# A change to a kernel

A Trainium2 kernel in raw Bass. Each change is traced through the code before it is run; then its result is given, and at the end why.

## The inputs

From the reference program:

~~~python
kernel_name = 'mk_pixart_resid_d1_seqx_r2_c351b1'
~~~

The reference program's inputs, by name, type and shape:

~~~text
x: float32 [8, 512, 512]
ctx_1024: float32 [8, 512, 512]
condB_pt: float32 [8]
_lenS2: int32 [8]
L0_xcond_W_a: float32 [512, 512]
L0_xcond_W_c: float32 [512, 1024]
L0_ffn_slot_init: float32 [64, 512]
L0_ffn_w1: float32 [1024, 256]
L0_ffn_b1: float32 [256]
L0_ffn_w2: float32 [256, 64]
L0_ffn_b2: float32 [64]
L0_ffn_tau: float32 [1]
L0_ffn_Wih: float32 [1536, 512]
L0_ffn_Whh: float32 [1536, 512]
L0_ffn_bih: float32 [1536]
L0_ffn_bhh: float32 [1536]
L0_ffn_wq: float32 [512, 128]
L0_ffn_bq: float32 [128]
L0_ffn_wk: float32 [512, 128]
L0_ffn_bk: float32 [128]
L0_ffn_wv: float32 [512, 512]
L0_ffn_bv: float32 [512]
L0_ffn_ln_g: float32 [512]
L0_ffn_ln_b: float32 [512]
L0_ffn_wvp: float32 [512, 512]
L0_ffn_bvp: float32 [512]
L0_ffn_wo: float32 [512, 512]
L0_ffn_bo: float32 [512]
~~~

## The kernel

This version passes the check below. Parts that the changes do not touch are left out, as marked.

~~~python
from contextlib import ExitStack
import concourse.bass as bass
from concourse import mybir
import numpy as np
F32, F32R, I32 = mybir.dt.float32, mybir.dt.float32r, mybir.dt.int32
ALU, ACT, AX = mybir.AluOpType, mybir.ActivationFunctionType, mybir.AxisListType
P = 128
NB, T, D = 8, 512, 512
KC = D // P
TPB = T // P
NT = NB * TPB
NPAIR = NB // 2
NS, TOPK = 64, 8
DQ, DH = D // 4, D // 2
HC = DH // P
GC = 3 * KC
REACH = 16.0
DEV = 128.0
WIN = 34
UNI, WS = WIN, WIN + 2
WG = 3
NG = -(-NB // WG)
# ... lines 23 to 30 stand in the diff
    return not is_int(v) or lo <= v < hi
def wait(eng, sem, value):
    if not is_int(value) or value > 0:
        eng.wait_ge(sem, value)
def wait_apart(eng, sem, value, aside):
    wait(eng, sem, value)
    if not is_int(value):
        eng.sem_inc(aside, 1)
def program(nc, d):
    ctx = ExitStack()
    ctx.enter_context(nc.allow_non_contiguous_dma(reason="a few hundred window positions, once"))
# ... lines 42 to 45 left out
    def place(name, shape, dt, where):
        size = int(np.prod(shape[1:])) * 4
        at = cursor[where]
        cursor[where] = -(-(at + size) // 32) * 32
        return nc.alloc_sbuf_tensor_at(name, shape, dt, offset=at)
# ... lines 51 to 65 stand in the diff
    region("b1", cursor["x"])
    WihT = place("WihT", [P, KC, 3 * D], F32, "b1")
    Wv = place("Wv", [P, KC, D], F32, "b1")
    Wq = place("Wq", [P, KC, DQ], F32, "b1")
# ... lines 70 to 74 left out
    xhT_hi = place("xhT_hi", [P, 2 * KC, T], F32R, "a2")
    xhT_lo = place("xhT_lo", [P, 2 * KC, T], F32R, "a2")
    region("early", a2_start)
    Wc2_raw = place("Wc2_raw", [P, KC, D], F32, "early")
    w1_raw = place("w1_raw", [P, KC, DH], F32, "early")
    w1b = place("w1b", [P, KC, DH], F32, "early")
# ... lines 81 to 94 stand in the diff
    xs = place("xs", [P, D], F32, "a2")
    h1T = place("h1T", [P, HC, T], F32, "a2")
    region("early2", cursor["a2"] - HC * T * 4)
    EW_hi = nc.alloc_sbuf_tensor_at("EW_hi", [WP, NG, D], F32R, offset=cursor["early2"] - NG * D * 4)
# ... lines 99 to 108 left out
    sc = place("sc", [P, NPAIR, P], F32, "b2")
    at = place("at", [P, NPAIR, P], F32, "b2")
    atT = place("atT", [P, NPAIR, P], F32, "b2")
    yn = place("yn", [P, 2, D], F32, "b2")
# ... lines 113 to 118 stand in the diff
    siT = place("siT", [P, KC, SLOTS], F32, "keep")
    ghT = place("ghT", [P, GC, NS], F32, "keep")
    Wp = place("Wp", [P, KC, D], F32, "keep")
    ident = place("ident", [P, P], F32, "keep")
    ones = place("ones", [P, P], F32, "keep")
    A2 = place("A2", [P, TPB, 2 * NS], F32, "keep")
    slotT = place("slotT", [P, KC, NS], F32, "keep")
# ... lines 126 to 132 stand in the diff
    neghalf, half = small("neghalf", 1), small("halfmask", 2)
    st1, mr1, ve1, nm1 = small("st1", 6), small("mr1", 2), small("ve1", 1), small("nm1", 1)
    st2, mr2, ve2 = small("st2", 6), small("mr2", 2), small("ve2", 1)
    negmax, e, esum, erec = small("negmax", 1), small("e", WS), small("esum", 1), small("erec", 1)
    stack = small("stack", WP)
# ... lines 138 to 147 stand in the diff
    lrow = early("lrow", TPB)
    pw, wast, wsi, wsf, widx = (early(n, NG, t) for n, t in
# ... lines 150 to 170 stand in the diff
    def S(name):
        if name not in sems:
            sems[name] = ctx.enter_context(nc.semaphore("s_" + name))
        return sems[name]
    def bc(ap, n, axis):
        shape = list(ap.shape)
        return ap.unsqueeze(axis).broadcast_to(shape[:axis] + [n] + shape[axis:])
    def mm3(pe, out, w_hi, w_lo, m_hi, m_lo, start, stop):
        pe.matmul(out, w_hi, m_hi, start=start, stop=False)
        pe.matmul(out, w_lo, m_hi, start=False, stop=False)
        return pe.matmul(out, w_hi, m_lo, start=False, stop=stop)
    x_v = d["x"].rearrange("(t p) n -> p t n", p=P)
    o_v = d["out"].rearrange("(t p) n -> p t n", p=P)
    def chunks(name, lo=0, n=KC):
        return d[name][lo * P:(lo + n) * P, :].rearrange("(c p) n -> p c n", p=P)
# ... lines 186 to 188 left out
        for dst, src in ((geo[0:WP, :], d["geo"]), (jrow[:, :], d["jrow"]), (prow[:, :], d["p"]),
                         (leni[:, :], d["len"])):
# ... lines 191 to 242 left out
    def _(pool):
# ... lines 244 to 247 left out
        pool.memset(A2[:, :, :], 0.0).then_inc(S("const"), 1)
        pool.wait_ge(S("zero"), 2)
        pool.affine_select(out=ident[:, :], in_=ident[:, :], compare_op=ALU.not_equal, fill=1.0, base=0,
                           pattern=[[-1, P]], channel_multiplier=1).then_inc(S("ident"), 1)
        pool.affine_select(out=half[:, 0:1], in_=half[:, 0:1], compare_op=ALU.is_gt, fill=0.0, base=NS,
                           pattern=[[0, 1]], channel_multiplier=-1).then_inc(S("half"), 1)
        pool.affine_select(out=half[:, 1:2], in_=half[:, 1:2], compare_op=ALU.is_ge, fill=0.0, base=-NS,
                           pattern=[[0, 1]], channel_multiplier=1).then_inc(S("half"), 1)
        pool.wait_ge(S("rowi"), 1)
# ... lines 257 to 262 stand in the diff
            pool.tensor_scalar(ve1[:, :], mr1[:, 1:2], EPS, None, ALU.add).then_inc(S("ve1"), 1)
            wait_apart(pool, S("ve1"), t + 1, S("aside_pool"))
            pool.tensor_tensor(mr1[:, 1:2], ve1[:, :], neghalf[:, :], ALU.pow).then_inc(S("rs1"), 1)
# ... lines 266 to 287 stand in the diff
            step(0, j)
# ... lines 289 to 296 stand in the diff
            pool.tensor_tensor(gd[:, c % 2, :].rearrange("p (b s) -> p b s", b=NB), bc(slotT[:, c, :], NB, 1),
                               gn[:, c % 2, :].rearrange("p (b s) -> p b s", b=NB), ALU.subtract).then_inc(S("gd"), 1)
        for g in range(NPAIR):
            pool.wait_ge(S("agb"), g + 1)
            pool.tensor_scalar(veb[:, :], mrb[:, 1:2], EPS, None, ALU.add).then_inc(S("veb"), 1)
            pool.wait_ge(S("veb"), g + 1)
            pool.tensor_tensor(mrb[:, 1:2], veb[:, :], neghalf[:, :], ALU.pow).then_inc(S("rsb"), 1)
# ... lines 304 to 306 left out
        def alpha_tiles(g):
            for i in range(2 * TPB):
                wait_apart(pool, S("oc"), 2 * TPB * g + i - 3, S("aside_pool"))
                par, q = i // TPB, i % TPB
# ... lines 311 to 316 left out
    def _(v):
        count = {}
        def link(ins, name):
            count[name] = count.get(name, 0) + 1
            ins.then_inc(S(name), 1)
            v.wait_ge(S(name), count[name])
# ... lines 323 to 347 left out
        link(v.tensor_reduce(anyv[:, :], r3(vlo[:, :])[:, :, 0:WIN], AX.X, ALU.max), "win")
        link(v.tensor_scalar(madd[:, :], vlo[:, :], 1.0, MASKED, ALU.subtract, ALU.mult), "win")
        link(v.memset(r3(madd)[:, :, UNI:WS], -MASKED), "win")
# ... lines 351 to 366 stand in the diff
        v.wait_ge(S("encWT"), KC)
        v.wait_ge(S("gall"), 1)
# ... lines 369 to 378 left out
        for c in range(KC):
            v.wait_ge(S("g_mm"), c + 1)
            src = banks[4 + c][:, 0:NB * WS]
            link(v.tensor_copy(G_hi[:, c, :], src), "g")
            v.tensor_tensor(G_lo[:, c, :], src, G_hi[:, c, :].bitcast(F32), ALU.subtract).then_inc(S("g_lo"), 1)
        v.wait_ge(S("gw"), 1)
        link(v.tensor_scalar(gw[0:WP, :], gw[0:WP, :], geo[0:WP, 1:2], None, ALU.max), "rt")
        for g in range(NG):
            v.wait_ge(S("ew_mm"), g + 1)
# ... lines 388 to 426 stand in the diff
                v.tensor_scalar(den[:, :], SI[:, KC * NS:(KC + 1) * NS], 1e-8, None, ALU.add).then_inc(S("den"), 1)
                v.wait_ge(S("den"), b + 1)
                v.reciprocal(den[:, :], den[:, :]).then_inc(S("rden"), 1)
# ... lines 430 to 448 stand in the diff
                v.wait_ge(S("rc"), s + 1)
                wait(v, S("at"), s)
                st = stack[:, :].rearrange("p (a n) -> p a n", a=3)
                v.tensor_scalar(st[:, 0, :].bitcast(F32R), e[:, :], erec[:, :], None, ALU.mult).then_inc(S("eh"), 1)
                v.tensor_scalar(st[:, 2, :].bitcast(F32R), e[:, :], erec[:, :], None, ALU.mult)
# ... lines 454 to 459 stand in the diff
                wait(v, S("h"), s + 2)
                v.bn_stats(st1[:, :], xin[:, j2, :]).then_inc(S("st1"), 1)
                wait_apart(v, S("st1"), s + 3, S("aside_v"))
                v.bn_aggr(mr1[:, :], st1[:, :]).then_inc(S("ag1"), 1)
            if live(s + 1):
# ... lines 465 to 470 stand in the diff
                v.reciprocal(krec[:, :], ksum[:, :]).then_inc(S("kr"), 1)
                v.wait_ge(S("kr"), k + 1)
                wait(v, S("si"), k - TPB + 1)
                v.tensor_scalar(A2[:, j, bass.ds(par * NS, NS)], kept[:, :], krec[:, :], None, ALU.mult).then_inc(S("a2"), 1)
                v.wait_ge(S("mr2all"), k + 1)
# ... lines 476 to 491 stand in the diff
            v.bn_stats(st1[:, :], xin[:, t, :]).then_inc(S("st1"), 1)
            v.wait_ge(S("st1"), t + 1)
            v.bn_aggr(mr1[:, :], st1[:, :]).then_inc(S("ag1"), 1)
        low_h(0)
        for it in range(3):
# ... lines 497 to 501 left out
        for it in range(NB - 1, NB + 3):
# ... lines 503 to 535 left out
        for g in range(NPAIR):
# ... lines 537 to 542 left out
            wait(v, S("ytr"), g - 1)
            v.tensor_scalar(yn[:, g % 2, :], yb[:, :], mrb[:, 0:1], mrb[:, 1:2], ALU.subtract, ALU.mult).then_inc(S("yn"), 1)
            v.wait_ge(S("yn"), g + 1)
        with v.Fori(0, NPAIR) as g:
            for i in range(2 * TPB):
                t = 2 * TPB * g + i
                v.wait_ge(S("oc"), t + 1)
# ... lines 550 to 566 stand in the diff
        act.wait_ge(S("gexp"), 1)
        act.mul(gall[:, :], gall[:, :], 1.0 / T).then_inc(S("gall"), 1)
        for c in range(KC):
            act.wait_ge(S("wp_mm"), c + 1)
            act.copy(Wp[:, c, :], banks[c][:, :]).then_inc(S("wp"), 1)
        def high_h(t):
            act.wait_ge(S("t1"), t + 1)
            act.copy(hT_hi[:, :, :], trH[:, :].rearrange("p (c n) -> p c n", c=KC)).then_inc(S("hh"), 1)
        def step(it, j):
# ... lines 576 to 585 stand in the diff
                dst = slice((j - 2) % TPB * P, (j - 2) % TPB * P + P)
# ... lines 587 to 616 stand in the diff
        high_h(0)
        for it in range(3):
# ... lines 619 to 623 left out
        for it in range(NB - 1, NB + 3):
            for j in range(TPB):
                step(it, j)
        for c in range(KC):
# ... lines 628 to 633 left out
            act.activation(gn[:, w, :], gn[:, w, :], ACT.Tanh, bias=bih[:, 2 * KC + c:2 * KC + c + 1]).then_inc(S("gn"), 1)
        for n, (dst, bias) in enumerate(((qT, bq), (kT, bk))):
            act.wait_ge(S("qk"), n + 1)
            act.activation(dst[:, :], banks[n][:, :], ACT.Identity, bias=bias[:, :]).then_inc(S("qkT"), 1)
        act.wait_ge(S("smx"), 1)
        for g in range(NPAIR):
            act.activation(at[:, g, :], sc[:, g, :], ACT.Exp, bias=nmax4[:, g:g + 1],
                           accum_out=asum4[:, g:g + 1]).then_inc(S("sex"), 1)
# ... lines 642 to 648 stand in the diff
                act.activation(ynT[:, g % 2, c, :], banks[g % 2][:, c * P:(c + 1) * P], ACT.Identity,
                               bias=lnb[:, c:c + 1], scale=lng[:, c:c + 1]).then_inc(S("ynT"), 1)
            act.wait_ge(S("sv_mm"), g + 1)
# ... lines 652 to 657 stand in the diff
            pe.wait_ge(S(f"encw{g}"), 16)
        for c in range(KC):
            for g in range(NG):
                last = pe.transpose(banks[c][:, g * WP:(g + 1) * WP], encw[:, g, c * P:(c + 1) * P], ident[0:WP, 0:WP])
            last.then_inc(S("encT"), 1)
# ... lines 663 to 665 left out
        with pe.If(f > 0):
            pe.sem_inc(S("u_read"), 1)
            with pe.Fori(0, NB * KC) as i:
                pe.wait_ge(S("u_in"), 16 * i + 16)
                pe.wait_ge(S("u_out"), i + 1)
                for l in range(TPB):
                    last = pe.matmul(banks[7][:, 0:1], encf[:, l, :], gall[:, bass.ds(l * NB + i // KC, 1)],
                                     start=l == 0, stop=l == TPB - 1)
                last.then_inc(S("u_mm"), 1)
                pe.wait_ge(S("u_mm"), i + 1)
                pe.sem_inc(S("u_read"), 1)
# ... lines 677 to 682 stand in the diff
                                 start=k == 0, stop=k == KC - 1)
            last.then_inc(S("g_mm"), 1)
        pe.wait_ge(S("in_wc1"), 16)
        for g in range(NG):
            for k in range(KC):
# ... lines 688 to 767 stand in the diff
                pe.wait_ge(S("xl"), TPB * (b + 1))
                wait(pe, S("ge"), HC * (b - 1) + o + 1)
                for c in range(KC):
                    last = mm3(pe, HB[o][:, :], w1_hi[:, c, o * P:(o + 1) * P], w1_lo[:, c, o * P:(o + 1) * P],
                               xhT_hi[:, bass.ds(par * KC + c, 1), :], xhT_lo[:, bass.ds(par * KC + c, 1), :],
                               c == 0, c == KC - 1)
                last.then_inc(S("w1"), 1)
# ... lines 775 to 799 stand in the diff
        with pe.Fori(3, NB - 1) as it:
            for j in range(TPB):
                step(it, j)
        for it in range(NB - 1, NB + 3):
            for j in range(TPB):
                step(it, j)
        pe.wait_ge(S("siv"), NB)
        pe.wait_ge(S("te"), NT)
        for c in range(KC):
            for gate in range(3):
                bank = banks[3 * (c % 2) + gate]
# ... lines 811 to 881 left out
def kernel(x, ctx_1024, condB_pt, _lenS2, L0_xcond_W_a, L0_xcond_W_c, L0_ffn_slot_init, L0_ffn_w1, L0_ffn_b1,
# ... lines 883 to 889 left out
    def columns(a):
        return _np.asarray(a).reshape(-1, P).T
    def row(a):
        return _np.asarray(a).reshape(1, -1)
    def turned(a):
        return _np.asarray(a).T
    rows = _np.arange(WP)
    batch = _np.minimum(WG * _np.arange(NG)[None, :] + (rows // WS)[:, None], NB - 1)
    geo = _np.concatenate([(rows % WS)[:, None], (rows % WS == UNI)[:, None], T * batch], axis=1)
    half = _np.arange(P) // NS
    data = {
# ... lines 901 to 912 stand in the diff
    }
    nc = _bacc.Bacc("TRN2", target_bir_lowering=False, num_devices=1)
# ... lines 915 to 923 left out
~~~

## The check

Each version is built for the chip and then run in the instruction-level simulator with its race detector on. The run must end, and the outputs must be finite and agree with the reference within bounds. A version can fail by a data race, a semaphore race, a deadlock, NaN or inf, wrong values, a read of memory that it has not written, or a refusal by the build. The simulator fills memory that was never written with NaN and refuses most reads of bytes that still belong to an earlier tile.

## Change 1, to the kernel above

~~~diff
--- before.py
+++ after.py
@@ -23,8 +23,11 @@
 WP = WG * WS
 MASKED = 1.0e9
 EPS = 1e-5
+VECS = (("b1", HC), ("bih", GC), ("bhh", GC), ("bq", 1), ("bk", 1), ("ln_g", KC), ("ln_b", KC), ("bvp", KC))
 SLOTS = NB * NS
-LAG_TOPK, LAG_SI = 2 * TPB, 2 * TPB + 1
+LAG_BATCH = 2
+LAG_TOPK, LAG_SI = LAG_BATCH * TPB, LAG_BATCH * TPB + 1
+GATES_STEP, GATES_A = KC, 4
 def is_int(v):
     return isinstance(v, int)
 def live(v, lo=0, hi=NT):
@@ -51,15 +54,15 @@
     region("x", base)
     X = place("X", [P, NT * D], F32, "x")
     region("early_x", base + 4 * D * 4)
-    WhhT = place("WhhT", [P, KC, 3 * D], F32, "early_x")
+    WaT = place("WaT", [P, KC, D], F32, "early_x")
+    Wc1T = place("Wc1T", [P, KC, D], F32, "early_x")
     WvpT = place("WvpT", [P, KC, D], F32, "early_x")
     Wo = place("Wo", [P, KC, D], F32, "early_x")
-    WaT = place("WaT", [P, KC, D], F32, "early_x")
-    Wc1T = place("Wc1T", [P, KC, D], F32, "early_x")
+    WhhT = place("WhhT", [P, KC, 3 * D], F32, "early_x")
     assert cursor["early_x"] <= cursor["x"]
     region("a1", cursor["x"])
-    Wc2_hi = place("Wc2_hi", [P, KC, D], F32R, "a1")
-    Wc2_lo = place("Wc2_lo", [P, KC, D], F32R, "a1")
+    GW_hi = place("GW_hi", [P, KC, WS + D], F32R, "a1")
+    GW_lo = place("GW_lo", [P, KC, WS + D], F32R, "a1")
     EW3 = place("EW3", [WP, NB, D], F32R, "a1")
     G_hi = place("G_hi", [P, KC, NB * WS], F32R, "a1")
     G_lo = place("G_lo", [P, KC, NB * WS], F32R, "a1")
@@ -81,14 +84,13 @@
     encw = place("encw", [WP, NG, D], F32, "early")
     encWT = place("encWT", [P, KC, NG * WP], F32, "early")
     encf = place("encf", [P, TPB, P], F32, "early")
-    bor = place("bor", [1, D], F32, "early")
     w2_raw = place("w2_raw", [P, HC, NS], F32, "early")
     assert cursor["early"] <= cursor["a2"]
     w1_hi = place("w1_hi", [P, KC, DH], F32R, "a2")
     w1_lo = place("w1_lo", [P, KC, DH], F32R, "a2")
     hT_hi = place("hT_hi", [P, KC, P], F32R, "a2")
     hT_lo = place("hT_lo", [P, KC, P], F32R, "a2")
-    hn = place("hn", [P, 2, D], F32, "a2")
+    hn = place("hn", [P, D], F32, "a2")
     xin = place("xin", [P, TPB, D], F32, "a2")
     th = place("th", [P, D], F32, "a2")
     xh = place("xh", [P, D], F32, "a2")
@@ -113,6 +115,8 @@
     ynT = place("ynT", [P, 2, KC, P], F32, "b2")
     SV = place("SV", [P, NPAIR, D], F32, "b2")
     stage = place("stage", [P, 4, P], F32, "b2")
+    nmax4, asum4, arec4 = (place(n, [P, NPAIR], F32, "b2") for n in ("nmax4", "asum4", "arec4"))
+    stb, mrb, veb = (place(n, [P, w], F32, "b2") for n, w in (("stb", 6), ("mrb", 2), ("veb", 1)))
     assert cursor["b2"] <= persist_start
     region("keep", persist_start)
     alT = place("alT", [P, NPAIR * TPB, P], F32, "keep")
@@ -126,7 +130,7 @@
     w2s = place("w2s", [P, HC, NS], F32, "keep")
     mr2all = place("mr2all", [P, 2 * NT], F32, "keep")
     rows = place("rows", [P, D], F32, "keep")
-    madd, b2s = rows[0:1, 0:NB * WS], rows[0:1, NB * WS:NB * WS + NS]
+    madd = rows[0:1, 0:NB * WS]
     bpr = rows[32:33, :]
     def small(name, cols, dt=F32, rows=P):
         return place(name, [rows, cols], dt, "keep")
@@ -138,10 +142,12 @@
     aTs = small("aTs", P, F32R)
     m8, negm8, kept, ek = small("m8", 8), small("negm8", 1), small("kept", NS), small("ek", NS)
     ksum, krec = small("ksum", 1), small("krec", 1)
+    b2s, lgs = small("b2s", NS), small("lgs", TPB * NS)
     den = small("den", NS)
-    b1, hb, slotmean, itau = small("b1", HC), small("hb", HC), small("slotmean", KC), small("itau", 1)
-    bih, bhh, brz = small("bih", GC), small("bhh", GC), small("brz", GC)
-    bq, bk, lng, lnb, bvp = small("bq", 1), small("bk", 1), small("lng", KC), small("lnb", KC), small("bvp", KC)
+    hb, slotmean, itau, brz = small("hb", HC), small("slotmean", KC), small("itau", 1), small("brz", GC)
+    vecs = small("vecs", sum(n for _, n in VECS))
+    starts = np.cumsum([0] + [n for _, n in VECS]).tolist()
+    b1, bih, bhh, bq, bk, lng, lnb, bvp = (vecs[:, a:a + n] for a, (_, n) in zip(starts, VECS))
     def early(name, cols, dt=F32, rows=P):
         return place(name, [rows, cols], dt, "early2")
     geo = early("geo", 2 + NG)
@@ -150,21 +156,23 @@
                                 (("pw", F32), ("wast", F32), ("wsi", I32), ("wsf", F32), ("widx", F32)))
     wcl, rowi, gw = early("wcl", NG), early("rowi", NG, I32), early("gw", NG)
     pall, gall = early("pall", NB), early("gall", TPB * NB)
-    b2r = early("b2r", NS, rows=1)
     jrow = early("jrow", WS, rows=1)
     prow, lenf, rast, rend, rsf, anyv = (early(n, NB, rows=1) for n in ("prow", "lenf", "rast", "rend", "rsf", "anyv"))
     leni, rsi, flag = early("leni", NB, I32, 1), early("rsi", NB, I32, 1), early("flag", 1, I32, 1)
     flagf = early("flagf", 1, rows=1)
     ridx, vlo = (early(n, NB * WS, rows=1) for n in ("ridx", "vlo"))
     assert cursor["early2"] <= persist_start
-    nmax4, asum4, arec4 = small("nmax4", NPAIR), small("asum4", NPAIR), small("arec4", NPAIR)
-    stb, mrb, veb = small("stb", 6), small("mrb", 2), small("veb", 1)
     assert cursor["keep"] <= nc.sbuf_usable_end, (cursor["keep"], nc.sbuf_usable_end)
     EW_lo = nc.alloc_sbuf_tensor_at("EW_lo", [WP, NG, D], F32R, offset=persist_start)
-    banks = [ctx.enter_context(nc.psum_tensor(f"bank{i}", [P, 512], F32)) for i in range(8)]
-    trH, trX, SA, OUT, H0, H1, LG, SI = banks
+    BANK = 512
+    psum = ctx.enter_context(nc.psum_tensor("psum", [P, 8 * BANK], F32))
+    banks = [psum[:, i * BANK:(i + 1) * BANK] for i in range(8)]
+    trH, trX, OA, OB, H0, H1, LG, SI = banks
     HB = (H0, H1)
-    ATC, ALC = 128, 256
+    HALF = D // 2
+    SC = BANK - HALF - WS
+    OUT = psum[:, 3 * BANK - HALF:3 * BANK + HALF]
+    ALC, ATC = TPB * NS, TPB * NS + P
     def tile_x(t):
         return X[:, bass.ds(t * D, D)]
     sems = {}
@@ -257,6 +265,10 @@
         for g in range(NG):
             pool.indirect_dma_start(encw[:, g, :], None, d["enc"],
                                     bass.IndirectOffsetOnAxis(ap=rowi[0:WP, g:g + 1], axis=0)).then_inc(S(f"encw{g}"), 16)
+        def keys(b):
+            at = bass.ds(b * WS, WS)
+            pool.tensor_copy(GW_hi[:, :, 0:WS], G_hi[:, :, at]).then_inc(S("keys"), 1)
+            pool.tensor_copy(GW_lo[:, :, 0:WS], G_lo[:, :, at]).then_inc(S("keys"), 1)
         def norm1(t, j):
             pool.wait_ge(S("ag1"), t + 1)
             wait_apart(pool, S("h"), t, S("aside_pool"))
@@ -266,22 +278,28 @@
             wait_apart(pool, S("rs1"), t + 1, S("aside_pool"))
             pool.tensor_scalar(nm1[:, :], mr1[:, 0:1], mr1[:, 1:2], -1.0, ALU.mult, ALU.mult).then_inc(S("nm1"), 1)
             pool.wait_ge(S("nm1"), t + 1)
-            wait_apart(pool, S("t1"), t - 1, S("aside_pool"))
-            pool.tensor_scalar(hn[:, j % 2, :], xin[:, j, :], mr1[:, 1:2], nm1[:, :],
+            wait_apart(pool, S("t1"), t, S("aside_pool"))
+            pool.tensor_scalar(hn[:, :], xin[:, j, :], mr1[:, 1:2], nm1[:, :],
                                ALU.mult, ALU.add).then_inc(S("h"), 1)
         def step(it, j):
             s = TPB * it + j
+            r = s - 1
+            if live(r):
+                wait_apart(pool, S("th"), r + 1, S("aside_pool"))
+                pool.tensor_tensor(tile_x(r), xin[:, (j - 1) % TPB, :], th[:, :], ALU.add).then_inc(S("x2"), 1)
+                wait_apart(pool, S("ag2"), r + 1, S("aside_pool"))
+                pool.tensor_scalar(ve2[:, :], mr2[:, 1:2], EPS, None, ALU.add).then_inc(S("ve2"), 1)
+                pool.wait_ge(S("ve2"), r + 1)
+                pool.tensor_tensor(mr2[:, 1:2], ve2[:, :], neghalf[:, :], ALU.pow).then_inc(S("rs2"), 1)
+                pool.wait_ge(S("rs2"), r + 1)
+                pool.tensor_copy(mr2all[:, bass.ds(2 * r, 2)], mr2[:, :]).then_inc(S("mr2all"), 1)
+            if j == TPB - 1 and live(it + 1, 0, NB):
+                wait_apart(pool, S("sc"), s + 1, S("aside_pool"))
+                keys(it + 1)
             if live(s + 2):
                 norm1(s + 2, (j + 2) % TPB)
-            if live(s):
-                wait_apart(pool, S("th"), s + 1, S("aside_pool"))
-                pool.tensor_tensor(tile_x(s), xin[:, j, :], th[:, :], ALU.add).then_inc(S("x2"), 1)
-                wait_apart(pool, S("ag2"), s + 1, S("aside_pool"))
-                pool.tensor_scalar(ve2[:, :], mr2[:, 1:2], EPS, None, ALU.add).then_inc(S("ve2"), 1)
-                pool.wait_ge(S("ve2"), s + 1)
-                pool.tensor_tensor(mr2[:, 1:2], ve2[:, :], neghalf[:, :], ALU.pow).then_inc(S("rs2"), 1)
-                pool.wait_ge(S("rs2"), s + 1)
-                pool.tensor_copy(mr2all[:, bass.ds(2 * s, 2)], mr2[:, :]).then_inc(S("mr2all"), 1)
+        pool.wait_ge(S("g_lo"), KC)
+        keys(0)
         norm1(0, 0)
         norm1(1, 1)
         for j in range(TPB):
@@ -289,8 +307,8 @@
         with pool.Fori(1, NB - 1) as it:
             for j in range(TPB):
                 step(it, j)
-        for j in range(TPB):
-            step(NB - 1, j)
+        for j in range(TPB + 1):
+            step(NB - 1 + j // TPB, j % TPB)
         for c in range(KC):
             pool.wait_ge(S("gn"), c + 1)
             pool.wait_ge(S("snt"), c - 1) if c > 1 else None
@@ -351,16 +369,23 @@
         link(v.tensor_scalar(r3(madd)[:, :, UNI:UNI + 1], bc(anyv[:, :], 1, 2), -MASKED, None, ALU.mult), "win")
         link(v.tensor_reduce(flagf[:, :], anyv[:, :], AX.X, ALU.add), "win")
         v.tensor_scalar(flag[:, :], flagf[:, :], -1.0, float(NB), ALU.mult, ALU.add).then_inc(S("flag"), 1)
-        v.wait_ge(S("in_misc"), 16 * 13)
+        v.wait_ge(S("in_misc"), 16 * 6)
         link(v.scalar_tensor_tensor(itau[:, :], itau[:, :], -1.0, itau[:, :], ALU.mult, ALU.max), "rt")
         link(v.tensor_scalar(itau[:, :], itau[:, :], 0.1, None, ALU.add), "rt")
         link(v.reciprocal(itau[:, :], itau[:, :]), "rt")
         link(v.tensor_scalar(w2s[:, :, :], w2_raw[:, :, :], itau[:, :], None, ALU.mult), "rt")
-        link(v.tensor_scalar(b2s[:, :], b2r[:, :], itau[0:1, :], None, ALU.mult), "rt")
+        link(v.tensor_scalar(b2s[:, :], b2s[:, :], itau[:, :], None, ALU.mult), "rt")
         link(v.tensor_reduce(slotmean[:, :], slotT[:, :, :], AX.X, ALU.add), "rt")
         v.tensor_scalar(slotmean[:, :], slotmean[:, :], 1.0 / NS, None, ALU.mult).then_inc(S("slotmean"), 1)
         link(v.tensor_tensor(brz[:, 0:2 * KC], bih[:, 0:2 * KC], bhh[:, 0:2 * KC], ALU.add), "rt")
         link(v.tensor_copy(brz[:, 2 * KC:], bhh[:, 2 * KC:]), "rt")
+        v.wait_ge(S("hb_mm"), 1)
+        v.tensor_tensor(hb[:, :], banks[6][:, 0:HC], b1[:, :], ALU.add).then_inc(S("hb"), 1)
+        v.wait_ge(S("bp_mm"), 1)
+        v.tensor_tensor(bpr, banks[7][32:33, :], bpr, ALU.add).then_inc(S("bp"), 1)
+        v.wait_ge(S("in_wc2"), 16)
+        link(v.tensor_copy(GW_hi[:, :, WS:], Wc2_raw[:, :, :]), "split")
+        link(v.tensor_tensor(GW_lo[:, :, WS:], Wc2_raw[:, :, :], GW_hi[:, :, WS:].bitcast(F32), ALU.subtract), "split")
         for c in range(KC):
             v.wait_ge(S("encT"), c + 1)
             v.tensor_copy(encWT[:, c, :], banks[c][:, 0:NG * WP]).then_inc(S("encWT"), 1)
@@ -388,39 +413,49 @@
             link(v.tensor_scalar(EW_hi[:, g, :], banks[g][0:WP, :], gw[0:WP, g:g + 1], None, ALU.mult), "ew")
             link(v.scalar_tensor_tensor(EW_lo[:, g, :], banks[g][0:WP, :], gw[0:WP, g:g + 1],
                                         EW_hi[:, g, :].bitcast(F32), ALU.mult, ALU.subtract), "ew")
-        v.wait_ge(S("in_wc2"), 16)
-        link(v.tensor_copy(Wc2_hi[:, :, :], Wc2_raw[:, :, :]), "split")
-        link(v.tensor_tensor(Wc2_lo[:, :, :], Wc2_raw[:, :, :], Wc2_hi[:, :, :].bitcast(F32), ALU.subtract), "split")
-        v.wait_ge(S("in_w1"), 32)
+        v.wait_ge(S("in_w1"), 16)
         link(v.tensor_copy(w1_hi[:, :, :], w1_raw[:, :, :]), "split")
         link(v.tensor_tensor(w1_lo[:, :, :], w1_raw[:, :, :], w1_hi[:, :, :].bitcast(F32), ALU.subtract), "split")
-        v.wait_ge(S("gh_mm"), 1)
-        g3 = lambda a, n: a.rearrange("p (j s) -> p j s", s=NS)
-        v.tensor_tensor(ghT[:, 0:8, :], g3(banks[4][:, :], 8), bc(brz[:, 0:8], NS, 2), ALU.add).then_inc(S("gh"), 1)
-        link(v.tensor_tensor(ghT[:, 8:12, :], g3(banks[5][:, 0:256], 4), bc(brz[:, 8:12], NS, 2), ALU.add), "rt")
-        v.tensor_scalar(ghT[:, 8:12, :], ghT[:, 8:12, :], 0.5, None, ALU.mult).then_inc(S("gh"), 1)
-        v.wait_ge(S("hb_mm"), 1)
-        v.tensor_tensor(hb[:, :], banks[6][:, 0:HC], b1[:, :], ALU.add).then_inc(S("hb"), 1)
-        v.wait_ge(S("bp_mm"), 1)
-        v.tensor_copy(bpr[:, :], banks[7][32:33, :]).then_inc(S("bp"), 1)
-        def stats1(t, j):
-            v.wait_ge(S(f"x_in{j}"), 16 * ((t // TPB) if is_int(t) else None) + 16) if is_int(t) else None
-            wait(v, S("h"), t)
-            v.bn_stats(st1[:, :], xin[:, j, :]).then_inc(S("st1"), 1)
-            v.wait_ge(S("st1"), t + 1)
-            v.bn_aggr(mr1[:, :], st1[:, :]).then_inc(S("ag1"), 1)
+        g3 = lambda a: a.rearrange("p (j s) -> p j s", s=NS)
+        def extras(s):
+            if s == GATES_STEP + GATES_A:
+                v.wait_ge(S("gh_mm"), GATES_A)
+                v.tensor_tensor(ghT[:, 0:8, :], g3(SI[:, :]), bc(brz[:, 0:8], NS, 2), ALU.add).then_inc(S("gh"), 1)
+            if s == GATES_STEP + GATES_A + 1:
+                v.wait_ge(S("gh_mm"), GATES_A + 1)
+                link(v.tensor_tensor(ghT[:, 8:12, :], g3(SI[:, 0:256]), bc(brz[:, 8:12], NS, 2), ALU.add), "rt")
+                v.tensor_scalar(ghT[:, 8:12, :], ghT[:, 8:12, :], 0.5, None, ALU.mult).then_inc(S("gh"), 1)
         def low_h(t):
             v.wait_ge(S("hh"), t + 1)
             v.tensor_tensor(hT_lo[:, :, :], trH[:, :].rearrange("p (c n) -> p c n", c=KC),
                             hT_hi[:, :, :].bitcast(F32), ALU.subtract).then_inc(S("hl"), 1)
         def step(it, j):
             s = TPB * it + j
-            par = (it % 2) if is_int(it) else it % 2
+            par = it % 2
             par_x = (it if j >= 2 else it + 1) % 2
-            k = s - LAG_TOPK
+            k, r = s - LAG_TOPK, s - 1
+            if is_int(s):
+                extras(s)
+            if live(k):
+                if j == 0:
+                    v.wait_ge(S("lg"), it - 1)
+                    wait(v, S("ek"), k)
+                    v.tensor_tensor(g3(lgs[:, :]), g3(LG[:, 0:TPB * NS]), bc(b2s[:, :], TPB, 1), ALU.add).then_inc(S("lgs"), 1)
+                    wait_apart(v, S("lgs"), it - 1, S("aside_v"))
+                lg = lgs[:, j * NS:(j + 1) * NS]
+                v.max(m8[:, :], lg).then_inc(S("m8"), 1)
+                v.wait_ge(S("m8"), k + 1)
+                v.tensor_scalar(negm8[:, :], m8[:, 0:1], -1.0, None, ALU.mult).then_inc(S("nm8"), 1)
+                v.match_replace(kept[:, :], m8[:, :], lg, -3.0e38).then_inc(S("mr"), 1)
+            if live(r):
+                v.wait_ge(S("x2"), r + 1)
+                v.bn_stats(st2[:, :], tile_x(r)).then_inc(S("st2"), 1)
+                v.wait_ge(S("st2"), r + 1)
+                wait_apart(v, S("mr2all"), r, S("aside_v"))
+                v.bn_aggr(mr2[:, :], st2[:, :]).then_inc(S("ag2"), 1)
             if live(s):
                 v.wait_ge(S("sc"), s + 1)
-                v.tensor_reduce(negmax[:, :], SA[:, 0:WS], AX.X, ALU.max, negate=True).then_inc(S("mx"), 1)
+                v.tensor_reduce(negmax[:, :], OA[:, SC:SC + WS], AX.X, ALU.max, negate=True).then_inc(S("mx"), 1)
             if j == 1 and live(it - 3, 0, NB):
                 b = it - 3
                 v.wait_ge(S("si"), TPB * (b + 1))
@@ -430,19 +465,6 @@
                 v.wait_ge(S("rden"), b + 1)
                 v.tensor_tensor(siT[:, :, bass.ds(b * NS, NS)], SI[:, 0:KC * NS].rearrange("p (c n) -> p c n", c=KC),
                                 bc(den[:, :], KC, 1), ALU.mult).then_inc(S("siv"), 1)
-            if live(s - 2):
-                v.wait_ge(S("xh"), s - 1)
-                dst = slice((j - 2) % TPB * P, (j - 2) % TPB * P + P)
-                v.tensor_tensor(xhT_lo[:, bass.ds(par_x * KC, KC), dst], trX[:, :].rearrange("p (c n) -> p c n", c=KC),
-                                xhT_hi[:, bass.ds(par_x * KC, KC), dst].bitcast(F32), ALU.subtract).then_inc(S("xl"), 1)
-            if live(k):
-                lg = LG[:, j * NS:(j + 1) * NS]
-                v.wait_ge(S("lg"), it - 1)
-                wait_apart(v, S("ek"), k, S("aside_v"))
-                v.max(m8[:, :], lg).then_inc(S("m8"), 1)
-                v.wait_ge(S("m8"), k + 1)
-                v.tensor_scalar(negm8[:, :], m8[:, 0:1], -1.0, None, ALU.mult).then_inc(S("nm8"), 1)
-                v.match_replace(kept[:, :], m8[:, :], lg, -3.0e38).then_inc(S("mr"), 1)
             if live(s):
                 v.wait_ge(S("ex"), s + 1)
                 v.reciprocal(erec[:, :], esum[:, :]).then_inc(S("rc"), 1)
@@ -454,6 +476,16 @@
                 v.wait_ge(S("eh"), s + 1)
                 v.scalar_tensor_tensor(st[:, 1, :], e[:, :], erec[:, :], st[:, 0, :], ALU.mult,
                                        ALU.subtract).then_inc(S("al"), 1)
+            if live(s - 2):
+                v.wait_ge(S("xh"), s - 1)
+                dst = slice((j - 2) % TPB * P, (j - 2) % TPB * P + P)
+                v.tensor_tensor(xhT_lo[:, bass.ds(par_x * KC, KC), dst], trX[:, :].rearrange("p (c n) -> p c n", c=KC),
+                                xhT_hi[:, bass.ds(par_x * KC, KC), dst].bitcast(F32), ALU.subtract).then_inc(S("xl"), 1)
+            if live(r):
+                v.wait_ge(S("rs2"), r + 1)
+                wait(v, S("t2"), r)
+                v.tensor_scalar(xh[:, :], tile_x(r),
+                                mr2[:, 0:1], mr2[:, 1:2], ALU.subtract, ALU.mult).then_inc(S("xn"), 1)
             if live(s + 2):
                 j2 = (j + 2) % TPB
                 v.wait_ge(S(f"x_in{j2}"), 16 * (it + (j + 2) // TPB) + 16)
@@ -465,6 +497,7 @@
                 low_h(s + 1)
             if live(k):
                 v.wait_ge(S("ek"), k + 1)
+                v.wait_ge(S("mr"), k + 1)
                 v.scalar_tensor_tensor(kept[:, :], kept[:, :], -2.9e38, ek[:, :], ALU.is_lt, ALU.mult,
                                        accum_out=ksum[:, :]).then_inc(S("ea"), 1)
                 v.wait_ge(S("ea"), k + 1)
@@ -476,16 +509,6 @@
                 wait(v, S("si"), k)
                 v.tensor_scalar(xs[:, :], tile_x(k), mr2all[:, bass.ds(2 * k, 1)], mr2all[:, bass.ds(2 * k + 1, 1)],
                                 ALU.subtract, ALU.mult).then_inc(S("xs"), 1)
-            if live(s):
-                v.wait_ge(S("x2"), s + 1)
-                v.bn_stats(st2[:, :], tile_x(s)).then_inc(S("st2"), 1)
-                v.wait_ge(S("st2"), s + 1)
-                wait_apart(v, S("mr2all"), s, S("aside_v"))
-                v.bn_aggr(mr2[:, :], st2[:, :]).then_inc(S("ag2"), 1)
-                v.wait_ge(S("rs2"), s + 1)
-                wait(v, S("t2"), s)
-                v.tensor_scalar(xh[:, :], tile_x(s),
-                                mr2[:, 0:1], mr2[:, 1:2], ALU.subtract, ALU.mult).then_inc(S("xn"), 1)
         for t in range(2):
             v.wait_ge(S(f"x_in{t}"), 16)
             wait(v, S("h"), t)
@@ -550,17 +573,15 @@
                 v.tensor_tensor(tile_x(t), tile_x(t), banks[i % 4][:, :], ALU.add).then_inc(S("o"), 1)
     @block.scalar
     def _(act):
-        for dst, src in ((slotT[:, :, :], chunks("slotT")), (w2_raw[:, :, :], chunks("w2", 0, HC)),
-                         (b1[:, :], d["b1"]), (b2r[:, :], d["b2"]), (itau[:, :], d["tau"].broadcast_to([P, 1])),
-                         (bih[:, :], d["bih"]), (bhh[:, :], d["bhh"]), (bq[:, :], d["bq"]), (bk[:, :], d["bk"]),
-                         (lng[:, :], d["ln_g"]), (lnb[:, :], d["ln_b"]), (bvp[:, :], d["bvp"]),
-                         (bor[:, :], d["bo"])):
-            act.dma_start(dst, src).then_inc(S("in_misc"), 16)
-        act.dma_start(w1_raw[:, :, :], chunks("w1")).then_inc(S("in_w1"), 16)
-        act.dma_start(w1b[:, :, :], chunks("w1", KC)).then_inc(S("in_w1"), 16)
-        act.dma_start(WhhT[:, :, :], chunks("WhhT")).then_inc(S("in_whh"), 16)
         act.dma_start(WvpT[:, :, :], chunks("WvpT")).then_inc(S("in_wvp"), 16)
         act.dma_start(Wo[:, :, :], chunks("wo")).then_inc(S("in_wo"), 16)
+        for dst, src in ((slotT[:, :, :], chunks("slotT")), (w2_raw[:, :, :], chunks("w2", 0, HC)),
+                         (vecs[:, :], d["vecs"]), (b2s[:, :], d["b2"].broadcast_to([P, NS])), (itau[:, :], d["tau"].broadcast_to([P, 1])),
+                         (bpr, d["bo"])):
+            act.dma_start(dst, src).then_inc(S("in_misc"), 16)
+        act.dma_start(w1b[:, :, :], chunks("w1", KC)).then_inc(S("in_w1b"), 16)
+        act.dma_start(w1_raw[:, :, :], chunks("w1")).then_inc(S("in_w1"), 16)
+        act.dma_start(WhhT[:, :, :], chunks("WhhT")).then_inc(S("in_whh"), 16)
         act.wait_ge(S("dist"), 2)
         act.activation(gw[0:WP, :], wcl[0:WP, :], ACT.Exp, scale=-1.0 / DEV).then_inc(S("gw"), 1)
         act.activation(gall[:, :], gall[:, :], ACT.Exp, scale=-1.0 / DEV).then_inc(S("gexp"), 1)
@@ -576,10 +597,16 @@
             s = TPB * it + j
             par_x = (it if j >= 2 else it + 1) % 2
             k, m = s - LAG_TOPK, s - LAG_SI
+            if j == 3 and live(it - 1, 0, NB):
+                b = it - 1
+                for o in range(HC):
+                    act.wait_ge(S("w1"), HC * b + o + 1)
+                    wait(act, S("lg"), b)
+                    act.activation(h1T[:, o, :], HB[o][:, :], ACT.Gelu, bias=hb[:, o:o + 1]).then_inc(S("ge"), 1)
             if live(s):
                 act.wait_ge(S("mx"), s + 1)
                 wait(act, S("al"), s)
-                act.activation(e[:, :], SA[:, 0:WS], ACT.Exp, bias=negmax[:, :], accum_out=esum[:, :]).then_inc(S("ex"), 1)
+                act.activation(e[:, :], OA[:, SC:SC + WS], ACT.Exp, bias=negmax[:, :], accum_out=esum[:, :]).then_inc(S("ex"), 1)
             if live(s - 2):
                 act.wait_ge(S("t2"), s - 1)
                 wait(act, S("w1"), HC * (it - (2 if j >= 2 else 3) + 1))
@@ -587,30 +614,20 @@
                 act.copy(xhT_hi[:, bass.ds(par_x * KC, KC), dst],
                          trX[:, :].rearrange("p (c n) -> p c n", c=KC)).then_inc(S("xh"), 1)
             if live(k):
-                act.wait_ge(S("mr"), k + 1)
                 act.wait_ge(S("nm8"), k + 1)
                 wait(act, S("ea"), k)
-                act.activation(ek[:, :], LG[:, j * NS:(j + 1) * NS], ACT.Exp, bias=negm8[:, :]).then_inc(S("ek"), 1)
-            if j == 3 and live(it - 1, 0, NB):
-                b = it - 1
-                for o in range(HC):
-                    act.wait_ge(S("w1"), HC * b + o + 1)
-                    wait(act, S("lg"), b)
-                    act.activation(h1T[:, o, :], HB[o][:, :], ACT.Gelu, bias=hb[:, o:o + 1]).then_inc(S("ge"), 1)
-            if live(s):
-                act.wait_ge(S("at"), s + 1)
-                if live(m):
-                    act.wait_ge(S("tt"), m + 1)
-                wait(act, S("cx"), s)
-                act.copy(aTs[0:WP, :], SA[0:WP, ATC:ATC + P]).then_inc(S("as"), 1)
+                act.activation(ek[:, :], lgs[:, j * NS:(j + 1) * NS], ACT.Exp, bias=negm8[:, :]).then_inc(S("ek"), 1)
+            if live(s + 1):
+                high_h(s + 1)
             if live(m):
                 act.wait_ge(S("tt"), m + 1)
                 b = it - 3 if j == 0 else it - 2
                 dst = (b // 2) * TPB + (j - 1) % TPB
-                act.copy(alT[:, bass.ds(dst, 1), :], bc(SA[:, ALC:ALC + P], 1, 1)).then_inc(S("te"), 1)
-            if live(s + 1):
-                high_h(s + 1)
+                act.copy(alT[:, bass.ds(dst, 1), :], bc(LG[:, ALC:ALC + P], 1, 1)).then_inc(S("te"), 1)
             if live(s):
+                act.wait_ge(S("at"), s + 1)
+                wait(act, S("cx"), s)
+                act.copy(aTs[0:WP, :], LG[0:WP, ATC:ATC + P]).then_inc(S("as"), 1)
                 act.wait_ge(S("cx"), s + 1)
                 wait(act, S("x2"), s)
                 act.activation(th[:, :], OUT[:, :], ACT.Tanh).then_inc(S("th"), 1)
@@ -642,7 +659,7 @@
         for g in range(NPAIR):
             act.wait_ge(S("v"), g + 1)
             act.copy(V[:, g, :], banks[4 + g][:, :]).then_inc(S("vs"), 1)
-        act.wait_ge(S("in_misc"), 16 * 13)
+        act.wait_ge(S("in_misc"), 16 * 6)
         for g in range(NPAIR):
             act.wait_ge(S("ytr"), g + 1)
             for c in range(KC):
@@ -652,6 +669,24 @@
             act.copy(SV[:, g, :], banks[2 + g % 2][:, :]).then_inc(S("sv"), 1)
     @block.tensor
     def _(pe):
+        pe.wait_ge(S("in_wvp"), 16)
+        pe.wait_ge(S("in_wo"), 16)
+        for c in range(KC):
+            for k in range(KC):
+                last = pe.matmul(banks[c][:, :], WvpT[:, k, c * P:(c + 1) * P], Wo[:, k, :], start=k == 0, stop=k == KC - 1)
+            last.then_inc(S("wp_mm"), 1)
+        pe.wait_ge(S("in_misc"), 16 * 6)
+        for k in range(KC):
+            last = pe.matmul(banks[7][32:33, :], bvp[:, k:k + 1], Wo[:, k, :], start=k == 0, stop=k == KC - 1)
+        last.then_inc(S("bp_mm"), 1)
+        pe.wait_ge(S("in_w1b"), 16)
+        pe.wait_ge(S("slotmean"), 1)
+        for o in range(HC):
+            for k in range(KC):
+                last = pe.matmul(banks[6][:, o:o + 1], w1b[:, k, o * P:(o + 1) * P], slotmean[:, k:k + 1],
+                                 start=k == 0, stop=k == KC - 1)
+        last.then_inc(S("hb_mm"), 1)
+        pe.wait_ge(S("wp"), KC)
         pe.wait_ge(S("ident"), 1)
         pe.wait_ge(S("const"), 3)
         for g in range(NG):
@@ -677,6 +712,8 @@
         pe.wait_ge(S("u_done"), 1)
         pe.wait_ge(S("encWT"), KC)
         pe.wait_ge(S("in_wa"), 16)
+        pe.wait_ge(S("hb"), 1)
+        pe.wait_ge(S("bp"), 1)
         for c in range(KC):
             for k in range(KC):
                 last = pe.matmul(banks[4 + c][:, 0:NB * WS], WaT[:, k, c * P:(c + 1) * P], encWT[:, k, 0:NB * WS],
@@ -688,80 +725,53 @@
                 last = pe.matmul(banks[g][0:WP, :], encWT[:, k, g * WP:(g + 1) * WP], Wc1T[:, k, :],
                                  start=k == 0, stop=k == KC - 1)
             last.then_inc(S("ew_mm"), 1)
-        pe.wait_ge(S("in_misc"), 16 * 13)
-        pe.wait_ge(S("in_whh"), 16)
-        pe.wait_ge(S("g_lo"), KC)
-        for j in range(GC):
-            for k in range(KC):
-                last = pe.matmul(banks[4 + j // 8][:, j % 8 * NS:(j % 8 + 1) * NS], WhhT[:, k, j * P:(j + 1) * P],
-                                 slotT[:, k, :], start=k == 0, stop=k == KC - 1)
-        last.then_inc(S("gh_mm"), 1)
-        pe.wait_ge(S("in_w1"), 32)
-        pe.wait_ge(S("slotmean"), 1)
-        for o in range(HC):
-            for k in range(KC):
-                last = pe.matmul(banks[6][:, o:o + 1], w1b[:, k, o * P:(o + 1) * P], slotmean[:, k:k + 1],
-                                 start=k == 0, stop=k == KC - 1)
-        last.then_inc(S("hb_mm"), 1)
-        pe.wait_ge(S("in_wo"), 16)
-        pe.wait_ge(S("in_wvp"), 16)
-        for k in range(KC):
-            pe.matmul(banks[7][32:33, :], bvp[:, k:k + 1], Wo[:, k, :], start=k == 0, stop=False)
-        pe.matmul(banks[7][32:33, :], ones[0:1, 0:1], bor[:, :], start=False, stop=True).then_inc(S("bp_mm"), 1)
-        pe.wait_ge(S("ew"), 2 * NG)
-        for c in range(KC):
-            for k in range(KC):
-                last = pe.matmul(banks[c][:, :], WvpT[:, k, c * P:(c + 1) * P], Wo[:, k, :], start=k == 0, stop=k == KC - 1)
-            last.then_inc(S("wp_mm"), 1)
-        def transpose_h(t, j):
+        def extras(s):
+            if GATES_STEP <= s <= GATES_STEP + GATES_A:
+                i = s - GATES_STEP
+                if i == 0:
+                    pe.wait_ge(S("in_whh"), 16)
+                n = 2 * KC // GATES_A if i < GATES_A else KC
+                if i == GATES_A:
+                    pe.wait_ge(S("gh"), 1)
+                for g in range(n):
+                    j = (i * n if i < GATES_A else 2 * KC) + g
+                    at = j * NS % BANK
+                    for k in range(KC):
+                        last = pe.matmul(SI[:, at:at + NS], WhhT[:, k, j * P:(j + 1) * P], slotT[:, k, :],
+                                         start=k == 0, stop=k == KC - 1)
+                last.then_inc(S("gh_mm"), 1)
+        def transpose_h(t):
             pe.wait_ge(S("h"), t + 1)
             wait(pe, S("hl"), t)
             for c in range(KC):
-                last = pe.transpose(trH[:, c * P:(c + 1) * P], hn[:, j % 2, c * P:(c + 1) * P], ident[:, :])
+                last = pe.transpose(trH[:, c * P:(c + 1) * P], hn[:, c * P:(c + 1) * P], ident[:, :])
             last.then_inc(S("t1"), 1)
         def step(it, j):
             s = TPB * it + j
             m = s - LAG_SI
             if live(s):
                 pe.wait_ge(S("hl"), s + 1)
-                wait(pe, S("as"), s)
-                if live(m - 1):
-                    pe.wait_ge(S("te"), m)
+                wait(pe, S("th"), s)
+                if j == 0:
+                    pe.wait_ge(S("keys"), 2 * it + 2)
                 for c in range(KC):
-                    gh = G_hi[:, c, bass.ds(it * WS, WIN)]
-                    gl = G_lo[:, c, bass.ds(it * WS, WIN)]
-                    mm3(pe, SA[:, 0:WIN], hT_hi[:, c, :], hT_lo[:, c, :], gh, gl, c == 0, c == KC - 1)
-                pe.matmul(SA[:, 0:WS], ones[0:1, :], madd[:, bass.ds(it * WS, WS)], start=False, stop=True,
+                    mm3(pe, OA[:, SC:], hT_hi[:, c, :], hT_lo[:, c, :], GW_hi[:, c, 0:WS + HALF], GW_lo[:, c, 0:WS + HALF],
+                        c == 0, c == KC - 1)
+                pe.matmul(OA[:, SC:SC + WS], ones[0:1, :], madd[:, bass.ds(it * WS, WS)], start=False, stop=True,
                           skip_group_check=True).then_inc(S("sc"), 1)
-                wait(pe, S("th"), s)
                 for c in range(KC):
-                    mm3(pe, OUT[:, :], hT_hi[:, c, :], hT_lo[:, c, :], Wc2_hi[:, c, :], Wc2_lo[:, c, :], c == 0, False)
-                pe.wait_ge(S("al"), s + 1)
-                pe.transpose(SA[0:WP, ATC:ATC + P], stack[:, :], ident[:, :]).then_inc(S("at"), 1)
+                    mm3(pe, OB[:, 0:HALF], hT_hi[:, c, :], hT_lo[:, c, :], GW_hi[:, c, WS + HALF:], GW_lo[:, c, WS + HALF:],
+                        c == 0, c == KC - 1)
             if live(m):
                 pe.wait_ge(S("a2"), m + 1)
-                if not live(s):
-                    wait(pe, S("te"), m)
-                pe.transpose(SA[:, ALC:ALC + P], A2[:, (j - 1) % TPB, :], ident[:, :]).then_inc(S("tt"), 1)
+                wait(pe, S("te"), m)
+                if j == 0:
+                    wait(pe, S("lgs"), it - 1 if not is_int(it) else min(it - 1, NB))
+                pe.transpose(LG[:, ALC:ALC + P], A2[:, (j - 1) % TPB, :], ident[:, :]).then_inc(S("tt"), 1)
             if live(s + 1):
-                transpose_h(s + 1, (j + 1) % TPB)
-            if live(m):
-                q = (j - 1) % TPB
-                b = it - 3 if j == 0 else it - 2
-                pe.wait_ge(S("xs"), m + 1)
-                if q == 0:
-                    wait(pe, S("siv"), b)
-                al = A2[:, q, bass.ds(b * 1 % 2 * NS if is_int(b) else (it + (1 if j == 0 else 0)) % 2 * NS, NS)]
-                for c in range(KC):
-                    pe.matmul(SI[:, c * NS:(c + 1) * NS], xs[:, c * P:(c + 1) * P], al,
-                              start=q == 0 and c == 0, stop=q == TPB - 1, skip_group_check=True)
-                pe.matmul(SI[:, KC * NS:(KC + 1) * NS], ones[:, :], al, start=False, stop=q == TPB - 1,
-                          skip_group_check=True).then_inc(S("si"), 1)
-            if live(s):
-                pe.wait_ge(S("as"), s + 1)
-                if is_int(s) and s == 0:
-                    pe.wait_ge(S("ew3"), 16 * WG * 3)
-                pe.matmul(OUT[:, :], aTs[0:WP, :], EW3[0:WP, bass.ds(it, 1), :], start=False, stop=True).then_inc(S("cx"), 1)
+                transpose_h(s + 1)
+            if is_int(s):
+                extras(s)
             if j in (1, 2) and live(it - 1, 0, NB):
                 b, o = it - 1, j - 1
                 par = (it + 1) % 2
@@ -775,25 +785,52 @@
             if j == 3 and live(it - 1, 0, NB):
                 b = it - 1
                 pe.wait_ge(S("ge"), HC * (b + 1))
-                wait(pe, S("ek"), TPB * b)
+                wait(pe, S("lgs"), b)
+                if live(m):
+                    pe.wait_ge(S("te"), m + 1)
                 for q in range(TPB):
                     out = LG[:, q * NS:(q + 1) * NS]
-                    pe.matmul(out, ones[0:1, :], b2s[:, :], start=True, stop=False)
                     for o in range(HC):
-                        last = pe.matmul(out, h1T[:, o, q * P:(q + 1) * P], w2s[:, o, :], start=False, stop=o == HC - 1)
+                        last = pe.matmul(out, h1T[:, o, q * P:(q + 1) * P], w2s[:, o, :], start=o == 0, stop=o == HC - 1)
                 last.then_inc(S("lg"), 1)
+            if live(s):
+                pe.wait_ge(S("al"), s + 1)
+                if live(m):
+                    pe.wait_ge(S("te"), m + 1)
+                elif is_int(s) and TPB * LAG_BATCH <= s:
+                    wait(pe, S("lgs"), it - 1)
+                pe.transpose(LG[0:WP, ATC:ATC + P], stack[:, :], ident[:, :]).then_inc(S("at"), 1)
             if live(s - 1):
                 pe.wait_ge(S("xn"), s)
                 wait(pe, S("xl"), s - 1)
                 for c in range(KC):
                     last = pe.transpose(trX[:, c * P:(c + 1) * P], xh[:, c * P:(c + 1) * P], ident[:, :])
                 last.then_inc(S("t2"), 1)
+            if live(s):
+                pe.wait_ge(S("as"), s + 1)
+                if is_int(s) and s == 0:
+                    pe.wait_ge(S("ew3"), 16 * WG * 3)
+                for n, out in enumerate((OA[:, BANK - HALF:], OB[:, 0:HALF])):
+                    last = pe.matmul(out, aTs[0:WP, :], EW3[0:WP, bass.ds(it, 1), n * HALF:(n + 1) * HALF], start=False,
+                                     stop=True, skip_group_check=True)
+                last.then_inc(S("cx"), 1)
+            if live(m):
+                q = (j - 1) % TPB
+                b = it - 3 if j == 0 else it - 2
+                pe.wait_ge(S("xs"), m + 1)
+                if is_int(m) and m == 0:
+                    pe.wait_ge(S("gh"), 2)
+                if q == 0:
+                    wait(pe, S("siv"), b)
+                al = A2[:, q, bass.ds(b % 2 * NS if is_int(b) else (it + (1 if j == 0 else 0)) % 2 * NS, NS)]
+                for c in range(KC):
+                    pe.matmul(SI[:, c * NS:(c + 1) * NS], xs[:, c * P:(c + 1) * P], al,
+                              start=q == 0 and c == 0, stop=q == TPB - 1, skip_group_check=True)
+                pe.matmul(SI[:, KC * NS:(KC + 1) * NS], ones[:, :], al, start=False, stop=q == TPB - 1,
+                          skip_group_check=True).then_inc(S("si"), 1)
         pe.wait_ge(S("split"), 4)
         pe.wait_ge(S("hb"), 1)
-        pe.wait_ge(S("wp"), KC)
-        pe.wait_ge(S("bp"), 1)
-        pe.wait_ge(S("gh"), 2)
-        transpose_h(0, 0)
+        transpose_h(0)
         for it in range(3):
             for j in range(TPB):
                 step(it, j)
@@ -901,12 +938,12 @@
         "x": _np.asarray(x).reshape(NB * T, D), "enc": _np.asarray(ctx_1024).reshape(NB * T, D),
         "p": row(condB_pt), "len": row(_lenS2),
         "WaT": turned(L0_xcond_W_a), "WcT": turned(L0_xcond_W_c),
-        "slotT": turned(L0_ffn_slot_init), "w1": L0_ffn_w1, "b1": columns(L0_ffn_b1), "w2": L0_ffn_w2,
-        "b2": row(L0_ffn_b2), "tau": row(L0_ffn_tau), "WihT": turned(L0_ffn_Wih), "WhhT": turned(L0_ffn_Whh),
-        "bih": columns(L0_ffn_bih), "bhh": columns(L0_ffn_bhh), "wq": L0_ffn_wq, "bq": columns(L0_ffn_bq),
-        "wk": L0_ffn_wk, "bk": columns(L0_ffn_bk), "wv": L0_ffn_wv, "bv": row(L0_ffn_bv),
-        "ln_g": columns(L0_ffn_ln_g), "ln_b": columns(L0_ffn_ln_b), "WvpT": turned(L0_ffn_wvp),
-        "bvp": columns(L0_ffn_bvp), "wo": L0_ffn_wo, "bo": row(L0_ffn_bo),
+        "slotT": turned(L0_ffn_slot_init), "w1": L0_ffn_w1, "w2": L0_ffn_w2, "b2": row(L0_ffn_b2),
+        "tau": row(L0_ffn_tau), "WihT": turned(L0_ffn_Wih), "WhhT": turned(L0_ffn_Whh), "wq": L0_ffn_wq,
+        "wk": L0_ffn_wk, "wv": L0_ffn_wv, "bv": row(L0_ffn_bv), "WvpT": turned(L0_ffn_wvp), "wo": L0_ffn_wo,
+        "bo": row(L0_ffn_bo),
+        "vecs": _np.concatenate([columns(a) for a in (L0_ffn_b1, L0_ffn_bih, L0_ffn_bhh, L0_ffn_bq, L0_ffn_bk,
+                                                      L0_ffn_ln_g, L0_ffn_ln_b, L0_ffn_bvp)], axis=1),
         "geo": geo.astype(_np.float32), "jrow": _np.arange(WS, dtype=_np.float32)[None, :],
         "lrow": _np.arange(T, dtype=_np.float32).reshape(TPB, P).T,
         "blockmask": _np.where(half[:, None] == half[None, :], _np.float32(0), _np.float32(-1e30)),
~~~

### Trace

1. Hunks in order.
- Constants: `VECS`, `LAG_BATCH`, `GATES_STEP` = 4, `GATES_A` = 4.
- "early_x" reordered, `WhhT` last; `Wc2_hi/lo` become `GW_hi/lo` [P, 4, 548].
- `bor` dropped; `hn` single-buffered.
- `nmax4`..`veb` move to "b2".
- `b2s` becomes [P, 64]; new `lgs`, `vecs`; `b2r` dropped.
- PSUM is one tensor: trH, trX, OA, OB, H0, H1, LG, SI. `SC` = 220, `OUT` = columns 1280..1792, `ALC` = 256, `ATC` = 384.
- Pool: `keys`, `norm1` waits `t1` ≥ t, the second norm lags one step, one extra step.
- Vector prologue: `hb`, `bpr`, `GW` split moved up; step reordered; `extras`; `lgs` copy.
- Scalar: DMA order, `in_misc` 6, `in_w1b`; Gelu first; reads of OA, LG, `lgs`.
- Tensor: `wp_mm`, `bp_mm`, `hb_mm` first; gate matmuls into SI at s = 4..8; both small transposes into LG.
- Host: `vecs`.

2. Counts. The `in_misc` list has six DMAs and every wait is `16 * 6`. `in_w1` has one DMA, waited at 16. "split" is linked four times against `pe.wait_ge(S("split"), 4)`. `gh_mm` rises at s = 4..8; vector waits 4 at s = 8 and 5 at s = 9. All agree.

3. Space. "a1" grows by 2·4·36·4 = 1152 bytes. "a2" loses 2048. "keep" gains 256 + 1024 and sheds the six small tiles. The region bounds are left out.

4. Is `WhhT` overwritten by X tiles before use? It starts at tile 4 + 16 = 20 and ends at tile 32. Its last read is at s = 8. Pool writes tile 20 after `th` ≥ 21, which follows `cx` of step 20. The PSUM page of the Trainium skill states that matmuls complete in program order, so the gate matmuls are done. `WvpT`, `Wo` (tiles 12..19) are read in the prologue.

5. Prologue banks. Encoder transposes overwrite banks 0..3 after `pe.wait_ge(S("wp"), KC)`. `g_mm` writes banks 4..7 after `hb` and `bp`. The removed block carried waits on `g_lo` and `ew`. Vector's w1 "split" links follow its `g` and `ew` work, each read signalled by `g_lo` or "ew", and PE waits `split` ≥ 4 before `transpose_h(0)`. Pool's `keys(0)` waits `g_lo` ≥ 4, and PE waits `keys` ≥ 2. Scalar reaches the `wp` copies after `dist`, which vector code before the `hb_mm` wait appears to feed; those lines are left out.

6. Bank OA. The `mm3` output is 292 columns, 220..512, inside one bank. Vector's `negmax` read waits `sc`; scalar's Exp waits `mx`. Between `sc` and `cx` PE writes only OB, LG, trH, SI, HB, trX. `cx` waits `as`, behind `at`, `al`, `ex`. Tanh waits `cx`; the next step waits `th` ≥ s. No overlap arises. The `cx` matmuls have `start=False` and no first-matmul clear touches OA or OB in between, so they accumulate.

7. `GW[:, :, 0:WS]`. `keys(it + 1)` at j = 3 waits `sc` ≥ s + 1. The later OB matmuls read columns 292.. only. PE at j = 0 waits `keys` ≥ 2·it + 2: 2 at it = 0, 16 at it = 7. Pool issues 2 + 2·7 = 16. Could a partial count mislead? At it = 1 the value 4 needs both copies, since `keys(2)` waits for `sc` of step 7. The matmul now reads all 36 columns; `G_hi` is written over `NB * WS` columns by `g`.

8. `hn`. `norm1(t)` waits `t1` ≥ t, the transpose of tile t−1. At pool step s, `norm1(s + 2)` needs `transpose_h(s + 1)`, in PE step s, which needs `h` ≥ s + 2 from pool step s−1. `norm1(1, 1)` needs `transpose_h(0)`, which precedes the loop. No cycle.

9. Cycle test at s = 9. Vector: `m8`, then `x2` ≥ 9 (pool step 9 needs `th` ≥ 9, scalar step 8), `sc` ≥ 10 (PE needs `hl` ≥ 10, `th` ≥ 9), `ex`, `al`, `xh` ≥ 8 (`t2` from PE step 8), `xn` ≥ 9, stats after `h` ≥ 11, `low_h(10)` after `hh` ≥ 11. PE step 9: `a2` ≥ 1 from vector step 8, `al`, `xn` ≥ 9, `as`. All are met in order. The load into `xin` slot (j + 2) must follow `x2` of tile s−2, done in pool step s−1; the load lines are left out.

10. Bank LG, `te` against `at`. `tt(m)` waits `te` ≥ m. It also follows `cx(s−1)`, which waited `as` ≥ s. `at(s)` waits `te` ≥ m + 1. Scalar's `as` copy waits `at`. The `lg` matmuls at j = 3 wait `te` ≥ m + 1 and `lgs` ≥ b, and precede `at(s)`, so the copy of `as` follows them.

11. Bank LG, vector's `lgs` read. At s = 8 (it = 2, j = 0) vector waits `lg` ≥ 1 and reads LG. Could scalar's `as(7)` copy be reading LG then? `lg` 1 rises in PE step 7 before `at(7)`. Vector's step 7 contains `al(7)`, then waits `xh` ≥ 6, `rs2` ≥ 7, `t2` ≥ 6, `h` ≥ 9, `hh` ≥ 9. `at(7)` waits `al` ≥ 8 only. So `at(7)` is issued after vector's `al(7)`, and vector's read needs an edge from `as` ≥ 8, which follows `at` ≥ 8.

12. Search for that edge. In vector step 7: `wait(v, S("at"), s)` is `at` ≥ 7, the previous transpose. `xh` ≥ 6 comes from `t2` of PE step 6. `hh` ≥ 9 is `high_h(8)`, which scalar issues before `as(7)` and which waits `t1` ≥ 9, raised in PE step 7 before `at(7)`. `h` ≥ 9 is from pool step 6. `rs2` ≥ 7 comes from pool step 7, behind `th` ≥ 7 of scalar step 6. `k` = −1 is not live. In step 8, `extras(8)` waits `gh_mm` ≥ 4, raised in PE step 7 before `lg`. `wait(v, S("ek"), 0)` is skipped. The old block that waited `x2` ≥ s + 1 at the end of the step, which implied `th`, `cx` and `as` of step s, has moved after the `lgs` read of the next step. No printed wait orders `at(7)` or `as(7)` against the read.

13. Consequence. PE's write to LG[0:108, 384:512], scalar's read of it, and vector's read of LG[:, 0:256] are unordered, in one bank and shared quadrants. The PSUM page of the Trainium skill states that disjoint columns of one bank × quadrant still collide, reads against reads included. The waits on `lgs` in PE guard only later accesses (`tt` at j = 0, `at(8)`, the `lg` matmuls at j = 3), not `at(7)`. At s = 12, `ek` ≥ 4 is from scalar step 11 before `as(11)`, so the gap recurs each batch.

14. Remaining places. SI: the second gate group waits `gh` ≥ 1, the first `si` matmul waits `gh` ≥ 2. `lgs` is rewritten after `ek` ≥ k. `bpr` is DMA-written before the add.

15. Weighing. Counts, OA and `hn` close. The LG gap at the first `lgs` read is open in the printed lines. Whether the detector treats disjoint columns of one tensor's bank as a conflict, the Trainium skill does not say; the check lists bank conflicts among races. The forecast is a data race on bank LG at s = 8.

Verdict before the run: it fails with a data race (chance of passing: 27 in 100).

### Result

The version failed with a data race.

~~~text
PsumBankConflict: PSUM bank conflict (core 0): DVE READ(psum) and the earlier PE WRITE(psum) both use PSUM bank 6, partitions 0-31, and nothing orders them: the earlier instruction is PE instruction #414 and engine DVE is only synchronized with PE instructions through #413.
Prior Instruction I-3554 :  PE Matmult wait:S[s_al]>=8 out=[dt.float32@psum_set+3456:[[4096, 108], [1, 128]]] in=[dt.float32@ident_111_set:[[128, 128], [1, 128]], dt.float32@stack_131_set:[[108, 128], [1, 108]]] start_tensor_calc=True stop_tensor_calc=True is_transpose=True tile_size=(128, 128) tile_position=(0, 0)  update:S[s_at]++1
Current Instruction I-1290 : DVE TensorTensor wait:S[s_lg]>=1 out=[dt.float32@lgs_140_set:[[256, 128], [1, 256]]] in=[dt.float32@psum_set+3072:[[4096, 128], [1, 256]], dt.float32@b2s_139_set:[[64, 128], [0, 4], [1, 64]]] op=AluOpType.add  update:S[s_lgs]++1
~~~

## Trying a fix

Steps 11 to 13 found this fault. PE #414 is `at(7)`, released by `s_al` >= 8, writing psum+3456 (LG from `ATC` = 384); the DVE add is the `lgs` read at s = 8, psum+3072. Its wait `s_lg` >= 1 reaches only #413. Waiting `as` >= s orders both `at(s - 1)` and scalar's copy.

~~~diff
--- before.py
+++ after.py
@@ -441,4 +441,6 @@
                     v.wait_ge(S("lg"), it - 1)
                     wait(v, S("ek"), k)
+                    if live(r):
+                        wait(v, S("as"), s)
                     v.tensor_tensor(g3(lgs[:, :]), g3(LG[:, 0:TPB * NS]), bc(b2s[:, :], TPB, 1), ALU.add).then_inc(S("lgs"), 1)
                     wait_apart(v, S("lgs"), it - 1, S("aside_v"))
~~~

`as` >= s follows `at(s - 1)` and scalar's LG read; `at(s)` still waits for a later `al`. No cycle appears, since `as(s - 1)` needs vector work only through step s - 1. At s = 36 the guard is off, but `lg` >= 8 already follows `te` >= 27 and every `as`. The remaining risks are a third register wait before one instruction, a left-out line, or a later hidden race. Chance of passing: 77 in 100.

The patched version passed the check.

The pass confirms that the missing order on LG was the fault and that none of the risks in the forecast broke the check; the patched version was not run on a chip. The patch cures the fault. At s = 8 it gives up the overlap of the `lgs` read with `at(7)` and scalar's copy. At the later batches the order was already there, so the wait adds none.

## Why change 1 failed

The rule comes from the Trainium skill, "PSUM — Partial Sum Buffer": two engines on one bank × quadrant must be ordered, even on disjoint columns. Before the change the `stack` transpose and scalar's `aTs` read used SA, another bank than LG. The `x2` wait at the end of vector's step also ordered them before its next step. On a chip an overlap would raise `PSUM_COLLISION` and could return wrong logits (not run).

The trace in hindsight. Steps 11 and 12 decided it. The last sentence of step 13 is false: the gap does not recur each batch. Before writing `xs`, vector's step 11 runs `wait(v, S("si"), k)` with k = 3. That count rises at the end of PE step 11, after `at(11)` and after `cx(11)`, which waited `as` ≥ 12. The same wait covers the later batches, so only s = 8 is open, where step 7 had no live k. Step 15 also says that the check lists bank conflicts among races; the printed check does not name them. The result settles the doubt of step 15: the detector counts disjoint columns of one bank as a conflict. The message does not report the pair of scalar's read and vector's read from step 13; the wait on `as` in the patched version closes it too. Steps 3, 5 and 9 rested on left-out lines; the patched version differs by one wait, so they raised no failure in the check.

To carry over. When a change packs several outputs into one PSUM bank or moves an end-of-step block later, check that every access to the bank, read or write, is ordered against each access by another engine to a quadrant that both touch, whichever columns they use. A wait on the producer of the columns read need not cover the others.
